# A change to a kernel

A Trainium2 kernel in Tile for eight cores. Each change is traced through the code before it is run; then its result is given, and at the end why.

## The inputs

From the reference program:

~~~python
kernel_name = 'mk_macaron_d1_jaxref_r4_bfa9d4'
~~~

The reference program's inputs, by name, type and shape, before any split over the cores:

~~~text
L0_attn_x: bfloat16 [8, 512, 256]
L0_attn_Wk: bfloat16 [256, 256]
L0_attn_Wq: bfloat16 [256, 256]
L0_attn_Wv: bfloat16 [256, 256]
L0_attn_Wo: bfloat16 [256, 256]
L0_attn_bo: bfloat16 [256]
L0_ffn_gate_w: bfloat16 [8, 256]
L0_ffn_shared_gate: bfloat16 [512, 256]
L0_ffn_shared_up: bfloat16 [512, 256]
L0_ffn_shared_down: bfloat16 [256, 512]
L0_ffn_r_gate: bfloat16 [8, 512, 256]
L0_ffn_r_up: bfloat16 [8, 512, 256]
L0_ffn_r_down: bfloat16 [8, 256, 512]
~~~

## The kernel

This version passes the check below.

~~~python
import contextlib
import concourse.bass as bass
import concourse.tile as tile
from concourse import mybir
from concourse.replica_groups import CoreAddress, get_dma_mask_from_physical, logical_to_physical_core_id
BF = mybir.dt.bfloat16
F16 = mybir.dt.float16
F32 = mybir.dt.float32
ALU = mybir.AluOpType
ACTF = mybir.ActivationFunctionType
AX = mybir.AxisListType
ALL = ("core_a", "core_b", "hbm")
CAP = 104, 128
def input_shard_spec():
    return {
        "L0_attn_x": (ALL, None, None),
        "L0_ffn_r_gate": (ALL, None, None),
        "L0_ffn_r_up": (ALL, None, None),
        "L0_ffn_r_down": (ALL, None, None),
    }
def A(t):
    return t[tuple(slice(None) for _ in t.shape)]
def bc(ap, dim, n):
    shape = list(ap.shape)
    shape[dim] = n
    return ap.broadcast_to(shape)
class K:
    def __init__(self, tc, ins, outs):
        self.tc, self.nc, self.ins, self.outs = tc, tc.nc, ins, outs
    def ps(self, shape, dt=F32, tag="ps"):
        self.n += 1
        return self.psum.tile(shape, dt, name=f"{tag}{self.n}", tag=tag, bufs={"ps": 6, "pv": 2}[tag])
    def sb(self, shape, dt, name, tag=None):
        return self.sbuf.tile(shape, dt, name=name, tag=tag or name)
    def consts(self):
        nc = self.nc
        sb = self.sb
        import numpy as np
        import ml_dtypes
        p = np.arange(128)
        cols = {}
        cols["idb"] = np.eye(128)
        cols["U"] = (p[:, None] < p[None, :]).astype(float)
        cols["ist"] = (p[:, None] % 64 == np.arange(64)[None]).astype(float)
        ist = cols.pop("ist")
        cols["i7"] = np.tile(7.0 * ist, (1, 4))
        row = np.arange(128) % 32
        ind = np.zeros((128, 128))
        ind[row == 0, :64] = -1.0
        ind[row == 1, 64:] = -1.0
        cols["ind"] = ind
        cols["pool16"] = (p[:, None] // 8 == np.arange(16)[None]) * 0.125
        half = (p[:, None] // 64 == np.arange(2)[None]).astype(float)
        cols["bones"] = np.repeat(half, 64, axis=1)
        cols["b32"] = np.repeat(half, 16, axis=1)
        def table(cols, npdt, dt, nm, eng):
            data = np.concatenate(list(cols.values()), axis=1).astype(npdt)
            t = sb([data.shape[0], data.shape[1]], dt, nm)
            eng.dma_start(out=t[:], in_=A(nc.inline_tensor(data, name="tab_" + nm)))
            o = 0
            for k, v in cols.items():
                setattr(self, k, t[:, o:o + v.shape[1]])
                o += v.shape[1]
        table({"idb": cols.pop("idb")}, ml_dtypes.bfloat16, BF, "cid", nc.sync)
        def later():
            fc = {}
            for C in set(CAP):
                fc[f"sid{C}"] = p[:, None] + float(C) * np.arange(8)[None]
            fc["rev8"] = np.tile(8.0 - np.arange(8)[None], (128, 4))
            fc["mask2"] = (p[:, None] % 32 // 16 == np.arange(2)[None]).astype(float)
            fc["i13"] = np.tile(13.0 / 15.0 * ist, (1, 4))
            table(fc, np.float32, F32, "cf32", nc.sync)
            self.rev8 = self.rev8.rearrange("p (a b) -> p a b", a=4)
            table(cols, ml_dtypes.bfloat16, BF, "cbf", nc.sync)
            for k in ("i13", "i7"):
                setattr(self, k, getattr(self, k).rearrange("p (a b) -> p a b", a=4))
            self.bones = self.bones.rearrange("p (a b) -> p a b", a=2)
            self.b32 = self.b32.rearrange("p (a b) -> p a b", a=2)
            hc = {"idh": np.eye(128), "iotas": np.tile(np.arange(1024.0)[None], (128, 1))}
            table(hc, np.float16, F16, "cf16", nc.sync)
        self.eps = sb([128, 1], F32, "eps")
        nc.vector.memset(self.eps[:], 1e-5)
        self.mhalf = sb([128, 4], F32, "mhalf")
        nc.vector.memset(self.mhalf[:], -0.5)
        self.ones = sb([128, 128], BF, "ones")
        nc.vector.memset(self.ones[:], 1.0)
        self.nones = sb([128, 128], BF, "nones")
        nc.vector.memset(self.nones[:], -1.0)
        self.onesh = sb([128, 128], F16, "onesh")
        nc.vector.memset(self.onesh[:], 1.0)
        return later
    def copy(self, eng, out, in_):
        if eng == "a":
            self.last_copy["a"] = self.nc.scalar.copy(out, in_)
        else:
            self.last_copy["d"] = self.nc.vector.tensor_copy(out, in_)
    def wpiece(self, pieces, out, nat, tag="ps"):
        nc = self.nc
        for i0 in range(0, len(pieces), 4):
            part = pieces[i0:i0 + 4]
            n = len(part) * 128
            pt = self.ps([128, n], BF, tag)
            for i, (m, a, j) in enumerate(part):
                nc.tensor.transpose(pt[:, i * 128:(i + 1) * 128], nat[m][:, a, j * 128:(j + 1) * 128], self.idb[:])
            self.copy("da"[i0 // 4 % 2], out[:, i0 * 128:i0 * 128 + n], pt[:])
    def layernorm(self, x, nm, engs, groups, pool=False, between=None):
        nc = self.nc
        st = self.sb([128, 4, 6], F32, nm + "st")
        mv = self.sb([128, 4, 2], F32, nm + "mv")
        rs = self.sb([128, 4], F32, nm + "rs")
        ln = self.sb([128, 4], F32, nm + "ln")
        nmr = self.sb([128, 4], F32, nm + "nmr")
        hi = self.sb([128, 4, 256], BF, nm + "hi")
        for k in groups:
            for c in k:
                nc.vector.bn_stats(st[:, c, :], x[c])
            for c in k:
                nc.vector.bn_aggr(mv[:, c, :], st[:, c, :])
            r = slice(k[0], k[-1] + 1)
            if pool:
                nc.vector.tensor_scalar(ln[:, r], mv[:, r, 1], 1e-5, None, ALU.add)
                last = nc.gpsimd.tensor_tensor(rs[:, r], ln[:, r], self.mhalf[:, r], ALU.pow)
            else:
                nc.scalar.activation(ln[:, r], mv[:, r, 1], ACTF.Ln, bias=self.eps[:])
                last = nc.scalar.activation(rs[:, r], ln[:, r], ACTF.Exp, scale=-0.5)
            with contextlib.ExitStack() as order:
                if between:
                    order.enter_context(self.tc.issue_after(between().ins))
                if any(engs[c] == "a" for c in k):
                    nc.vector.scalar_tensor_tensor(nmr[:, r], mv[:, r, 0], -1.0, rs[:, r], ALU.mult, ALU.mult)
                for c in k:
                    if engs[c] == "a":
                        self.normed = nc.scalar.activation(hi[:, c, :], x[c], ACTF.Identity, scale=rs[:, c:c + 1], bias=nmr[:, c:c + 1])
                    else:
                        nc.vector.tensor_scalar(hi[:, c, :], x[c], mv[:, c, 0:1], rs[:, c:c + 1], ALU.subtract, ALU.mult)
        return hi, rs, last
    def split(self, src, nm, shape, tags=(None, None)):
        hi, lo = self.sb(shape, BF, nm + "_h", tag=tags[0]), self.sb(shape, BF, nm + "_l", tag=tags[1])
        self.nc.vector.tensor_copy(A(hi), src)
        self.nc.vector.tensor_tensor(A(lo), src, A(hi), ALU.subtract)
        return hi, lo
    def gate_weights(self, gw):
        nc, sb = self.nc, self.sb
        sm = sb([8, 1], F32, "gsm")
        nc.vector.reduce_sum(sm[:], gw[:], AX.X)
        nc.vector.tensor_scalar(sm[:], sm[:], 1.0 / 256, None, ALU.mult)
        gc = sb([8, 256], F32, "gc")
        nc.vector.tensor_scalar(gc[:], gw[:], sm[:], None, ALU.subtract)
        parts = self.split(gc[:], "gc", [8, 256])
        gp = self.ps([128, 2, 2, 8], BF)
        self.gwT = sb([128, 2, 2, 8], BF, "gwT")
        for k in range(2):
            for h in range(2):
                nc.tensor.transpose(gp[:, k, h, :], parts[k][:, h * 128:(h + 1) * 128], self.idb[0:8, 0:8])
        nc.vector.tensor_copy(self.gwT[:], gp[:])
        self.gwTh = sb([128, 2, 2, 8], BF, "gwTh")
        nc.vector.tensor_copy(self.gwTh[:], gp[:].rearrange("p k h e -> p h k e"))
    def logits1(self, xT):
        lg = self.ps([128, 4, 8], tag="pv")
        for c in range(4):
            for k in range(4):
                self.nc.tensor.matmul(lg[:, c, :], xT[:, k % 2, c * 128:(c + 1) * 128], self.gwT[:, k // 2, k % 2, :], start=(k == 0), stop=(k == 3))
        return lg
    def wo_gate(self):
        nc, sb = self.nc, self.sb
        tp = self.ps([128, 2, 256], BF, "pv")
        for h in range(2):
            for d in range(2):
                nc.tensor.transpose(tp[:, h, d * 128:(d + 1) * 128], self.wo[:, d, h * 128:(h + 1) * 128], self.idb[:])
        woT = sb([128, 2, 256], BF, "woT")
        nc.scalar.copy(woT[:], tp[:])
        bp = self.ps([128, 2, 2], BF, "pv")
        for h in range(2):
            nc.tensor.transpose(bp[:, h, 0:1], self.bo[0:1, h * 128:(h + 1) * 128], self.idb[0:1, 0:1])
        boT = sb([128, 2], BF, "boT")
        nc.vector.tensor_copy(boT[:], bp[:, :, 0])
        gp = self.ps([128, 2, 8], tag="pv")
        for d in range(2):
            for k in range(4):
                nc.tensor.matmul(gp[:, d, :], woT[:, k % 2, d * 128:(d + 1) * 128], self.gwT[:, k // 2, k % 2, :], start=(k == 0), stop=(k == 3))
        self.wog = self.split(gp[:], "wog", [128, 2, 8])
        gb = self.ps([1, 8], tag="pv")
        for k in range(4):
            nc.tensor.matmul(gb[:], boT[:, k % 2:k % 2 + 1], self.gwT[:, k // 2, k % 2, :], start=(k == 0), stop=(k == 3))
        self.bog = self.split(gb[:], "bog", [1, 8])
    def logits_x1(self):
        nc = self.nc
        lg = self.ps([128, 5, 2, 8])
        for c in range(4):
            t = slice(c * 128, (c + 1) * 128)
            for h in range(2):
                nc.tensor.matmul(lg[:, c], self.x1T[0][:, h, t], self.gwTh[:, h], start=(h == 0), stop=False)
            for h in range(2):
                nc.tensor.matmul(lg[:, c, 0], self.x1T[1][:, h, t], self.gwT[:, 0, h, :], start=False, stop=(h == 1))
        for k in range(2):
            nc.tensor.matmul(lg[:, 4, 0], self.ones[0:1, :], self.bog[k][:], start=(k == 0), stop=(k == 1))
        self.lgx1 = self.sb([128, 4, 8], F32, "lgx1")
        lb = self.sb([128, 8], F32, "lgb")
        nc.vector.tensor_copy(lb[:], lg[:, 4, 0])
        nc.vector.tensor_tensor(self.lgx1[:], lg[:, 0:4, 1], bc(lb[:].unsqueeze(1), 1, 4), ALU.add)
        nc.vector.tensor_tensor(self.lgx1[:], lg[:, 0:4, 0], self.lgx1[:], ALU.add)
    def logits2(self, oT):
        lg = self.ps([128, 4, 8], tag="pv")
        nc = self.nc
        for c in range(4):
            t = slice(c * 128, (c + 1) * 128)
            terms = [(oT[:, d, t], w[:, d, :]) for w in self.wog for d in (1, 0)]
            for i, (l, r) in enumerate(terms):
                nc.tensor.matmul(lg[:, c, :], l, r, start=(i == 0), stop=(i == len(terms) - 1))
        out = self.sb([128, 4, 8], F32, "lg2")
        nc.vector.tensor_add(out[:], lg[:], self.lgx1[:])
        return out
    def warm(self, n):
        w = self.ps([128, 512], tag="pv")
        for i in range(n):
            self.nc.tensor.matmul(w[:], self.wall[0][:, 0, 0:128], self.wall[0][:, 0, 0:512], start=True, stop=True)
    def xtrans(self, xn, out, engs):
        nc = self.nc
        for h in range(2):
            pt = self.ps([128, 512], BF)
            for c in range(4):
                nc.tensor.transpose(pt[:, c * 128:(c + 1) * 128], xn[:, c, h * 128:(h + 1) * 128], self.idb[:])
            self.copy(engs[h], out[:, h, :], pt[:])
    def wg(self, W, h, f):
        return W[0][:, h * 512 + f * 128:h * 512 + (f + 1) * 128]
    def wu(self, W, h, f):
        if f < 3:
            return W[0][:, 1024 + h * 384 + f * 128:1024 + h * 384 + (f + 1) * 128]
        return W[1][:, h * 128:(h + 1) * 128]
    def wd(self, W, f):
        return W[1][:, 256 + f * 256:256 + (f + 1) * 256]
    def ffn(self, x, xs, nm, two_phase, logits, engs):
        nc, tc = self.nc, self.tc
        sb, ps = self.sb, self.ps
        PE = mybir.EngineType.PE
        C = CAP[0 if two_phase else 1]
        sid = getattr(self, f"sid{C}")
        with tc.manual_schedule(engines={PE}):
            route = {}
            def pick():
                lg = logits()
                mx = sb([128, 4], F32, "mx")
                nc.vector.reduce_max(mx[:], lg[:], AX.X)
                eq = sb([128, 4, 8], F32, "eq")
                nc.vector.tensor_tensor(eq[:], lg[:], bc(mx[:].unsqueeze(2), 2, 8), ALU.is_ge)
                nc.vector.tensor_mul(eq[:], eq[:], self.rev8[:])
                mc = sb([128, 4], F32, "mc")
                nc.vector.reduce_max(mc[:], eq[:], AX.X)
                oh = sb([128, 4, 8], BF, "oh")
                i = nc.vector.tensor_tensor(oh[:], eq[:], bc(mc[:].unsqueeze(2), 2, 8), ALU.is_equal)
                route.update(mx=mx, mc=mc, oh=oh, done=i)
                return i
            if two_phase:
                with tc.high_priority():
                    hi, rs, ex = self.layernorm(xs, "f", engs, [(0, 1, 2, 3)])
                    with tc.issue_after(self.evac.ins):
                        self.silu_table = nc.scalar.preload_act_table_set("silu_and_others")
                    pick()
            else:
                with tc.high_priority(), tc.issue_after(self.o_done.ins):
                    hi, rs, _ = self.layernorm(xs, "f", engs, [(0, 1, 2, 3)], pool=True, between=pick)
            pre = self.silu_table
            mx, mc, oh = route["mx"], route["mc"], route["oh"]
            with tc.high_priority():
                sc = sb([128, 4], F32, "sc")
                with tc.issue_after(route["done"].ins):
                    nc.vector.tensor_tensor(sc[:], mx[:], rs[:], ALU.mult)
                with tc.issue_after(pre.ins):
                    nc.scalar.activation(sc[:], sc[:], ACTF.Tanh, scale=0.5)
                nc.vector.tensor_scalar(sc[:], sc[:], 0.5, 0.5, ALU.mult, ALU.add)
            def ranks():
                rk = ps([128, 4, 8])
                for c in range(4):
                    nc.tensor.matmul(rk[:, c, :], self.U[:], oh[:, c, :], start=True, stop=(c == 0))
                    for c2 in range(c):
                        nc.tensor.matmul(rk[:, c, :], self.ones[:], oh[:, c2, :], start=False, stop=(c2 == c - 1))
                return rk
            if not two_phase:
                self.warm(6)
                with tc.high_priority():
                    rk = ranks()
                self.warm(4)
            hT = sb([128, 2, 512], BF, "fhT")
            with tc.high_priority():
                self.xtrans(hi, hT, "ad")
            if not two_phase:
                with tc.issue_after(self.last_copy["a"].ins):
                    for c in range(4):
                        nc.scalar.copy(x[:, c, :], xs[c])
            if two_phase:
                self.shared_weights(0)
            def shared_gu(f):
                g_, u_ = ps([128, 512]), ps([128, 512])
                for h in range(2):
                    nc.tensor.matmul(g_[:], self.wg(self.shw, h, f), hT[:, h, :], start=(h == 0), stop=(h == 1))
                for h in range(2):
                    nc.tensor.matmul(u_[:], self.wu(self.shw, h, f), hT[:, h, :], start=(h == 0), stop=(h == 1))
                return g_, u_
            sh = sb([128, 4, 512], BF, "sh")
            def shared_act(f, gu):
                sg = self.sbuf2.tile([128, 512], BF, name=f"ssg{f}{nm}", tag="ssg")
                with tc.issue_after(pre.ins):
                    nc.scalar.activation(sg[:], gu[0][:], ACTF.Silu)
                with tc.issue_after(placed.ins):
                    nc.vector.scalar_tensor_tensor(sh[:, f, :], gu[1][:], 0.5, sg[:], ALU.mult, ALU.mult)
            with tc.high_priority():
                if two_phase:
                    rk = ranks()
                t = sb([128, 4, 8], F32, "rkt")
                nc.vector.tensor_mul(t[:], rk[:], oh[:])
                rank = sb([128, 4], F32, "rank")
                nc.vector.reduce_sum(rank[:], t[:], AX.X)
                slot = sb([128, 4], F32, "slot")
                nc.vector.tensor_scalar(slot[:], mc[:], -float(C), 8.0 * C, ALU.mult, ALU.add)
                nc.vector.tensor_add(slot[:], slot[:], rank[:])
                ov = sb([128, 4], F32, "ov")
                nc.vector.tensor_scalar(ov[:], rank[:], float(C), None, ALU.is_ge)
                nc.vector.scalar_tensor_tensor(slot[:], ov[:], 4096.0, slot[:], ALU.mult, ALU.add)
                P = sb([128, 4, 1024], BF, "P", tag="big1")
                for c in range(4):
                    with contextlib.ExitStack() as order:
                        if not two_phase:
                            order.enter_context(tc.issue_after(self.last_copy["d"].ins))
                        placed = nc.vector.tensor_scalar(P[:, c, :8 * C], self.iotas[:, :8 * C], slot[:, c:c + 1], sc[:, c:c + 1], ALU.is_equal, ALU.mult)
            for f in range(4):
                if f == 2 and two_phase:
                    self.shared_weights(1)
                shared_act(f, shared_gu(f))
            PT = sb([128, 8, 512], BF, "PT", tag="big2")
            xsT = sb([128, 2, 1024], BF, "xsT")
            for hf in range(2):
                for h in range(2):
                    pp = ps([128, 4 * C])
                    r = slice(hf * 4 * C, (hf + 1) * 4 * C)
                    for c in range(4):
                        nc.tensor.matmul(pp[:], hi[:, c, h * 128:(h + 1) * 128], P[:, c, r], start=(c == 0), stop=(c == 3))
                    self.copy("da"[h], xsT[:, h, r], pp[:])
            dg = sb([128, 4, 128], F16, "dg")
            for c in range(4):
                nc.vector.tensor_scalar(dg[:, c, :], self.idh[:], slot[:, c:c + 1], None, ALU.mult)
            ovs = sb([128, 1], F32, "ovs")
            nc.vector.reduce_sum(ovs[:], ov[:], AX.X)
            ovb = sb([128, 1], BF, "ovb")
            nc.vector.tensor_copy(ovb[:], ovs[:])
            srow_p = ps([128, 512])
            for c in range(4):
                nc.tensor.matmul(srow_p[:, c * 128:(c + 1) * 128], self.onesh[:], dg[:, c, :], start=True, stop=True)
            srow = sb([128, 512], F16, "srow")
            nc.scalar.copy(srow[:], srow_p[:])
            ovp = ps([1, 1])
            nc.tensor.matmul(ovp[:], ovb[:], self.ones[:, 0:1], start=True, stop=True)
            ovi = sb([1, 1], mybir.dt.int32, "ovi")
            nc.vector.tensor_copy(ovi[:], ovp[:])
            ye = sb([128, 8, 256], BF, "ye")
            he = sb([128, 8, 512], BF, "he")
            sg = sb([128, 8, 512], BF, "sg")
            def W(e):
                return (self.wall[0][:, e, :], self.wall[1][:, e, :])
            def gu(p_, base, fn, e, fs):
                for i, f in enumerate(fs):
                    for h in range(2):
                        nc.tensor.matmul(p_[:, i * C:(i + 1) * C], fn(W(e), h, f), xsT[:, h, e * C:(e + 1) * C], start=(h == 0), stop=(h == 1))
            def silu(e, g_):
                with tc.issue_after(pre.ins):
                    nc.scalar.activation(sg[:, e, :4 * C], g_[:], ACTF.Silu)
            last = [None]
            def down(e):
                y_ = ps([C, 256])
                for f in range(4):
                    nc.tensor.matmul(y_[:], he[:, e, f * C:(f + 1) * C], self.wd(W(e), f), start=(f == 0), stop=(f == 3))
                last[0] = nc.scalar.copy(ye[:C, e, :], y_[:])
                nc.vector.tensor_scalar(PT[:C, e, :], srow[:C], sid[:C, e:e + 1], 0.5, ALU.is_equal, ALU.mult)
            if two_phase:
                for e in range(8):
                    g_ = ps([128, 4 * C])
                    gu(g_, 0, self.wg, e, range(4))
                    silu(e, g_)
                    u_ = ps([128, 3 * C])
                    gu(u_, 0, self.wu, e, range(3))
                    nc.vector.tensor_mul(he[:, e, :3 * C], u_[:], sg[:, e, :3 * C])
                for e in range(9):
                    if e < 8:
                        u_ = ps([128, C])
                        gu(u_, 0, self.wu, e, range(3, 4))
                        nc.vector.tensor_mul(he[:, e, 3 * C:4 * C], u_[:], sg[:, e, 3 * C:4 * C])
                    if e:
                        down(e - 1)
            else:
                for e in range(9):
                    if e < 8:
                        g_ = ps([128, 4 * C])
                        gu(g_, 0, self.wg, e, range(4))
                        silu(e, g_)
                        u_ = ps([128, 4 * C])
                        gu(u_, 0, self.wu, e, range(4))
                        nc.vector.tensor_mul(he[:, e, :4 * C], u_[:], sg[:, e, :4 * C])
                    if e:
                        down(e - 1)
            if two_phase:
                with tc.issue_after(last[0].ins):
                    nc.scalar.preload_act_table_set("natural_log_exp_and_others")
            self.overflow(ovi, ov, oh, sc, hi, x, pre, nm, two_phase)
            fin = [ps([128, 256])[:] for c in range(4)]
            for c in range(4):
                y_ = fin[c]
                for f in range(4):
                    nc.tensor.matmul(y_, sh[:, f, c * 128:(c + 1) * 128], self.wd(self.shw, f), start=(f == 0), stop=False)
                for e in range(8):
                    nc.tensor.matmul(y_, PT[:C, e, c * 128:(c + 1) * 128], ye[:C, e, :], start=False, stop=(e == 7 and not two_phase))
                if two_phase:
                    nc.tensor.matmul(y_, self.idb[:], x[:, c, :], start=False, stop=True)
                else:
                    nc.vector.tensor_add(self.xo[:, c, :], y_, x[:, c, :])
        return fin
    def overflow(self, ovi, ov, oh, sc, hi, x, pre, nm, restore):
        nc, tc = self.nc, self.tc
        sb, ps = self.sb, self.ps
        cnt = nc.values_load(ovi[0:1, 0:1], min_val=0, max_val=512)
        with tc.If(cnt > 0), tc.manual_schedule(engines={mybir.EngineType.Activation}):
            nc.scalar.preload_act_table_set("silu_and_others")
            xs = sb([128, 4, 256], BF, "ovxs")
            for c in range(4):
                nc.vector.tensor_scalar(xs[:, c, :], hi[:, c, :], sc[:, c:c + 1], None, ALU.mult)
            xT = sb([128, 2, 512], BF, "ovxT")
            self.xtrans(xs, xT, "da")
            m = sb([128, 4, 8], F32, "ovm")
            nc.vector.tensor_tensor(m[:], oh[:], bc(ov[:].unsqueeze(2), 2, 8), ALU.mult)
            nc.vector.tensor_scalar(m[:], m[:], 0.5, None, ALU.mult)
            with tc.For_i(0, 8) as e:
                W = [w[:, bass.ds(e, 1), :].rearrange("p a f -> p (a f)") for w in self.wall]
                me = sb([128, 4, 1], F32, "ovme")
                nc.vector.tensor_copy(me[:], m[:, :, bass.ds(e, 1)])
                h_ = sb([128, 4, 512], BF, "ovh", tag="xsT")
                for f in range(4):
                    g_, u_ = ps([128, 512]), ps([128, 512])
                    for h in range(2):
                        nc.tensor.matmul(g_[:], self.wg(W, h, f), xT[:, h, :], start=(h == 0), stop=(h == 1))
                    for h in range(2):
                        nc.tensor.matmul(u_[:], self.wu(W, h, f), xT[:, h, :], start=(h == 0), stop=(h == 1))
                    s_ = sb([128, 512], BF, "ovs_")
                    nc.scalar.activation(s_[:], g_[:], ACTF.Silu)
                    nc.vector.tensor_mul(h_[:, f, :], u_[:], s_[:])
                for c in range(4):
                    y_ = ps([128, 256])
                    for f in range(4):
                        nc.tensor.matmul(y_[:], h_[:, f, c * 128:(c + 1) * 128], self.wd(W, f), start=(f == 0), stop=(f == 3))
                    nc.vector.scalar_tensor_tensor(x[:, c, :], y_[:], me[:, c, :], x[:, c, :], ALU.mult, ALU.add)
            if restore:
                nc.scalar.preload_act_table_set("natural_log_exp_and_others")
    def attn(self, x1p):
        nc, tc = self.nc, self.tc
        sb, ps = self.sb, self.ps
        with tc.high_priority():
            xn, _, _ = self.layernorm(x1p, "a", "dada", [(0,), (1,), (2,), (3,)])
        with tc.manual_schedule(engines={mybir.EngineType.PE}):
            return self.attn_body(x1p, xn)
    def attn_body(self, x1p, xn):
        nc, tc = self.nc, self.tc
        sb, ps = self.sb, self.ps
        F = self.filler(x1p, xn)
        def warm(n):
            for i in range(n):
                nc.tensor.matmul(wbank[:], self.wall[0][:, 0, 0:128], self.wall[0][:, 0, 0:512], start=True, stop=True)
        wbank = ps([128, 512])
        self.wo_gate()
        warm(8)
        with tc.high_priority():
            xlp = ps([128, 2, 64], tag="pv")
            for h in range(2):
                for c in range(4):
                    nc.tensor.matmul(xlp[:, h, c * 16:(c + 1) * 16], xn[:, c, h * 128:(h + 1) * 128], self.pool16[:], start=True, stop=True)
            xlT = sb([128, 2, 64], BF, "xlT")
            nc.vector.tensor_copy(xlT[:], xlp[:])
        F["xnT"](0)
        warm(1)
        with tc.high_priority():
            qlp = ps([128, 2, 64], tag="pv")
            klp = ps([128, 2, 64], tag="pv")
            for dst, w in ((qlp, self.wq), (klp, self.wk)):
                for d in range(2):
                    for h in range(2):
                        nc.tensor.matmul(dst[:, d, :], w[:, h, d * 128:(d + 1) * 128], xlT[:, h, :], start=(h == 0), stop=(h == 1))
            QL = sb([128, 2, 2, 64], BF, "QL")
            KL = sb([128, 2, 2, 64], BF, "KL")
            for par in range(2):
                nc.vector.tensor_scalar(QL[:, :, par, :], qlp[:], self.mask2[:, par:par + 1], 0.25, ALU.mult, ALU.mult)
            klT = sb([128, 2, 64], BF, "klT")
            nc.scalar.copy(klT[:], klp[:])
        self.QL, self.KL, self.klT = QL, KL, klT
        F["xnT"](1)
        warm(2)
        with tc.high_priority():
            X, XT, XX, cc = [], [], [], []
            l2 = [ps([128, 2, 64], tag="pv" if g % 2 else "ps") for g in range(4)]
            for d in range(2):
                for g in range(4):
                    r = slice(32 * g, 32 * g + 32)
                    nc.tensor.matmul(l2[g][:, d, :], QL[r, d], klT[r, d, :], start=True, stop=True)
        F["KL"]()
        F["kT"](0)
        F["kT"](1)
        F["qT"](0)
        F["qT"](1)
        warm(2)
        with tc.high_priority():
            m2 = [sb([128, 4], F32, f"m2{G}") for G in range(2)]
            e2 = [sb([128, 4, 64], F32, f"e2{G}") for G in range(2)]
            r2 = [sb([128, 4], F32, f"r2{G}") for G in range(2)]
            for G in range(2):
                for gl in range(2):
                    nc.vector.reduce_max(m2[G][:, 2 * gl:2 * gl + 2], l2[2 * G + gl][:], AX.X, negate=True)
            for i in range(4):
                nc.scalar.activation(e2[0][:, i, :], l2[i // 2][:, i % 2, :], ACTF.Exp, bias=m2[0][:, i:i + 1], accum_out=r2[0][:, i:i + 1])
            for gl in range(2):
                i = slice(2 * gl, 2 * gl + 2)
                nc.vector.tensor_tensor(e2[1][:, i, :], l2[2 + gl][:], bc(m2[1][:, i].unsqueeze(2), 2, 64), ALU.add)
            nc.scalar.activation(e2[1][:], e2[1][:], ACTF.Exp)
            for G in range(2):
                if G:
                    nc.vector.reduce_sum(r2[1][:], e2[1][:], AX.X)
                nc.vector.reciprocal(r2[G][:], r2[G][:])
                XX.append(sb([128, 8, 64], BF, f"X{G}"))
                X.append(XX[G][:, 4:8])
                nc.vector.tensor_tensor(X[G], e2[G][:], bc(r2[G][:].unsqueeze(2), 2, 64), ALU.mult)
        def transposed(G):
            with tc.high_priority():
                xt = ps([128, 4, 64], BF, tag="pv")
                for i in range(4):
                    for par in range(2):
                        r = slice(par * 64, par * 64 + 64)
                        nc.tensor.transpose(xt[r, i, :], X[G][r, i, :], self.idb[r, r])
                XT.append(XX[G][:, 0:4])
                nc.scalar.copy(XT[G], xt[:])
                cs = ps([128, 4, 64], tag="pv")
                nc.tensor.matmul(cs[:], self.bones[:], X[G], start=True, stop=True)
                cm = sb([128, 4], F32, f"cm{G}")
                nc.vector.reduce_max(cm[:], cs[:], AX.X)
                nc.vector.reciprocal(cm[:], cm[:])
                cc.append(bc(cm[:].unsqueeze(2), 2, 64))
        def mm(out, l, rr):
            for i in range(4):
                for par in range(2):
                    r = slice(par * 64, par * 64 + 64)
                    m = nc.tensor.matmul(out[r, i, :], l[r, i, :], rr[r, i, :], start=True, stop=True)
            return m
        def mm2(out, *terms):
            for i in range(4):
                for j, (l, rr) in enumerate(terms):
                    for par in range(2):
                        r = slice(par * 64, par * 64 + 64)
                        m = nc.tensor.matmul(out[r, i, :], l[r, i, :], rr[r, i, :], start=(j == 0), stop=(j == len(terms) - 1))
            return m
        zy = XX
        tw = {}
        T = self.T
        def steps(G):
            for it in range(6):
                def tl(nm, n=1):
                    return self.sbuf2.tile([128, n * 4, 64], BF, name=f"{nm}{G}_{it}", tag=f"{nm}{G}")
                last = it == 5
                Am, B, H, AV, new = tl("A"), tl("B"), tl("H"), tl("AV", 2), tl("zy", 2)
                z, y = zy[G][:, 0:4], zy[G][:, 4:8]
                with tc.high_priority():
                    a = ps([128, 4, 64], tag="pv")
                    mm(a, XT[G], z)
                    if it == 0:
                        nc.vector.tensor_tensor(Am[:], a[:], cc[G], ALU.mult)
                    else:
                        nc.scalar.copy(Am[:], a[:])
                    nc.vector.tensor_tensor(B[:], Am[:], self.i7, ALU.subtract)
                    nc.gpsimd.tensor_tensor(H[:], Am[:], self.i13, ALU.subtract)
                yield
                if last:
                    ts = []
                    for k in range(3):
                        with tc.high_priority():
                            t = ps([128, 4, 16], tag="pv")
                            for i in range(4):
                                p = 4 * (i % 2) + 2 * G + i // 2
                                for j, (l, rr) in enumerate((((B, T["W"][:, p, :]),), ((Am, ts and ts[-1][:, i, :]),), ((H, T["W"][:, p, :]), (Am, ts and ts[-1][:, i, :])))[k]):
                                    for par in range(2):
                                        r = slice(par * 64, par * 64 + 64)
                                        nc.tensor.matmul(t[r, i, :], l[r, i, :], rr[r], start=(j == 0), stop=(j == 1 or k < 2))
                            ts.append(sb([128, 4, 16], BF, f"tw{G}{k}"))
                            nc.vector.tensor_scalar(ts[-1][:], t[:], 1.0 if k else 1.0 / 15.0, None, ALU.mult)
                        tw[G] = ts[-1]
                        yield
                    return
                with tc.high_priority():
                    b = ps([128, 8, 64], tag="pv")
                    mm(b[:, 4:8], Am, Am)
                    mm(b[:, 0:4], B, y)
                    nc.scalar.mul(AV[:], b[:], 15.0 ** -0.5)
                    V, A2 = AV[:, 0:4], AV[:, 4:8]
                yield
                with tc.high_priority():
                    c = ps([128, 8, 64], tag="pv")
                    mm2(c[:, 0:4], (y, H), (V, A2))
                    mm2(c[:, 4:8], (H, y), (A2, V))
                    if it == 0:
                        for j in range(2):
                            nc.vector.scalar_tensor_tensor(new[:, 4 * j:4 * j + 4], c[:, 4 * j:4 * j + 4], -3.75, cc[G], ALU.mult, ALU.mult)
                    elif G:
                        nc.vector.tensor_scalar(new[:], c[:], -3.75, None, ALU.mult)
                    else:
                        nc.scalar.mul(new[:], c[:], -3.75)
                    zy[G] = new
                yield
        run = [steps(G) for G in range(2)]
        transposed(0)
        F["v"](0)
        next(run[0])
        transposed(1)
        F["v"](2)
        gaps = {
            1: [("s3max", 0)], 3: [("x1t", 0, 0), ("warm", 1)], 4: [("x1t", 0, 1)], 5: [("warm", 2)], 6: [("x1t", 1, 0), ("warm", 1)],
            7: [("m3T", 0)], 8: [("s3max", 1)], 9: [("e3", 0, 0)], 10: [("x1t", 1, 1)], 11: [("e3", 0, 1)], 12: [("warm", 1)],
            14: [("m3T", 1)], 15: [("s1max", 0)], 16: [("e3", 1, 0)], 17: [("lg",)], 18: [("e3", 1, 1)],
            20: [("W", 0)], 21: [("m1T", 0)], 22: [("s1max", 1)], 23: [("e1", 0, 0)], 24: [("warm", 1)], 25: [("e1", 0, 1)], 26: [("warm", 1)],
            27: [("W", 1), ("warm", 1)], 28: [("m1T", 1)], 29: [("e1", 1, 0)], 30: [("e1", 1, 1)], 31: [("open", 0)], 32: [("den", 0)], 33: [("open", 1)], 34: [("den", 1)],
            35: [("open", 2)], 36: [("warm", 1)],
        }
        F["warm"] = warm
        x1h, x1l = T["x1"]
        xp = []
        def opened(c):
            xp.append(ps([128, 256]))
            for i, (l, r_) in enumerate(((self.idb, x1h[:, c, :]), (self.idb, x1l[:, c, :]), (self.ones, self.bo[:]))):
                nc.tensor.matmul(xp[c][:], l[:], r_, start=(i == 0), stop=False)
        F["open"] = opened
        for i in range(38):
            next(run[(i + 1) % 2], 0)
            for piece in gaps.get(i + 1, ()):
                F[piece[0]](*piece[1:])
        with tc.high_priority():
            Mb = self.Mb
            mp = ps([128, 8, 16], tag="pv")
            for G in range(2):
                for i in range(4):
                    p = 4 * (i % 2) + 2 * G + i // 2
                    for par in range(2):
                        r = slice(par * 64, par * 64 + 64)
                        nc.tensor.matmul(mp[r, p, :], zy[G][r, 4 + i, :], tw[G][r, i, :], start=True, stop=True)
            if not xp:
                opened(0)
            warm(2)
            for par in range(2):
                nc.vector.tensor_scalar(Mb[64 * par:64 * par + 64, :, par, :], mp[64 * par:64 * par + 64], -3.75, None, ALU.mult)
            oT = sb([128, 2, 512], BF, "oT")
            num = [ps([128, 512], tag="pv") for d in range(2)]
            for d in range(2):
                for g in range(4):
                    nc.tensor.matmul(num[d][g * 32:(g + 1) * 32, :], Mb[:, d * 4 + g], T["E1"][:, d * 4 + g, :], start=True, stop=True)
            for c in range(len(xp), 4):
                opened(c)
            for hf in range(2):
                t = slice(hf * 256, hf * 256 + 256)
                for d in range(2):
                    done = nc.vector.tensor_mul(oT[:, d, t], num[d][:, t], T["rden"][:, d, t])
            self.o_done = done
            for c in range(4):
                for d in range(2):
                    nc.tensor.matmul(xp[c][:], oT[:, d, c * 128:(c + 1) * 128], self.wo[:, d, :], start=False, stop=(d == 1))
        return xp, oT
    def filler(self, x1p, xn):
        nc, tc = self.nc, self.tc
        sb, ps = self.sb, self.ps
        T = self.T = {}
        x1h = sb([128, 4, 256], BF, "x1h", tag="sh")
        x1l = sb([128, 4, 256], BF, "x1l", tag="xsT")
        x1f = sb([128, 4, 256], F32, "x1f", tag="x2")
        T["x1"] = x1h, x1l
        for c in range(4):
            nc.scalar.copy(x1f[:, c, :], x1p[c])
            nc.gpsimd.tensor_copy(x1h[:, c, :], x1f[:, c, :])
            nc.gpsimd.tensor_tensor(x1l[:, c, :], x1f[:, c, :], x1h[:, c, :], ALU.subtract)
        xnT = sb([128, 2, 512], BF, "fhT")
        def xnt(h):
            pt = ps([128, 512], BF)
            for c in range(4):
                nc.tensor.transpose(pt[:, c * 128:(c + 1) * 128], xn[:, c, h * 128:(h + 1) * 128], self.idb[:])
            self.copy("ad"[h], xnT[:, h, :], pt[:])
        kT = sb([128, 2, 512], BF, "kT")
        qT = sb([128, 2, 512], BF, "qT")
        def kl():
            for par in range(2):
                nc.gpsimd.tensor_scalar(self.KL[:, :, par, :], self.klT[:], self.mask2[:, par:par + 1], None, ALU.mult)
        def proj(dst, w, d, scale):
            p_ = ps([128, 512])
            for h in range(2):
                nc.tensor.matmul(p_[:], w[:, h, d * 128:(d + 1) * 128], xnT[:, h, :], start=(h == 0), stop=(h == 1))
            nc.scalar.mul(dst[:, d, :], p_[:], scale)
        v = sb([128, 4, 8, 33], BF, "v")
        nc.gpsimd.memset(v[:, :, :, 32:33], 1.0)
        def s3max(d):
            bank = [ps([128, 512]) for g in range(4)]
            for g in range(4):
                r = slice(32 * g, 32 * g + 32)
                nc.tensor.matmul(bank[g][:], self.QL[r, d], kT[r, d, :], start=True, stop=True)
            for g in range(4):
                nc.vector.reduce_max(self.m3[:, d, g, 0:1], bank[g][:], AX.X)
        def s1max(d):
            bank = [ps([128, 4, 2, 64]) for g in range(4)]
            for c in range(4):
                for g in range(4):
                    r = slice(32 * g, 32 * g + 32)
                    nc.tensor.matmul(bank[g][:, c], qT[r, d, c * 128:(c + 1) * 128], self.KL[r, d], start=True, stop=True)
            for g in range(4):
                nc.vector.reduce_max(self.m1[:, :, d, g, 0:2], bank[g][:], AX.X)
        E3 = sb([128, 4, 8, 128], BF, "E3", tag="big1")
        E1 = sb([128, 8, 512], BF, "E1", tag="big2")
        m3T = sb([128, 2, 128], BF, "m3T")
        m1T = sb([128, 2, 512], BF, "m1T")
        rden = sb([128, 2, 512], F32, "rden", tag="ye")
        T["E1"], T["rden"] = E1, rden
        def m3t(d):
            m3p = ps([128, 128], BF)
            nc.tensor.transpose(m3p[:], self.m3[:, d].rearrange("p a b -> p (a b)"), self.idb[:])
            nc.scalar.copy(m3T[:, d], m3p[:])
        def e3(d, k):
            gs = (2 * k, 2 * k + 1)
            bank = {g: ps([128, 4, 128]) for g in gs}
            for c in range(4):
                for g in gs:
                    r = slice(32 * g, 32 * g + 32)
                    nc.tensor.matmul(bank[g][:, c, :], self.nones[r, :], m3T[r, d, :], start=True, stop=False)
                for g in gs:
                    r = slice(32 * g, 32 * g + 32)
                    nc.tensor.matmul(bank[g][:, c, :], kT[r, d, c * 128:(c + 1) * 128], self.QL[r, d], start=False, stop=True)
            for g in gs:
                nc.scalar.activation(E3[:, :, d * 4 + g, :], bank[g][:], ACTF.Exp)
        def m1t(d):
            m1p = ps([128, 512], BF)
            for c in range(4):
                nc.tensor.transpose(m1p[:, c * 128:(c + 1) * 128], self.m1[:, c, d].rearrange("p a b -> p (a b)"), self.idb[:])
            nc.vector.tensor_copy(m1T[:, d, :], m1p[:])
        def e1(d, k):
            gs = (2 * k, 2 * k + 1)
            bank = {g: ps([128, 512]) for g in gs}
            for g in gs:
                r = slice(32 * g, 32 * g + 32)
                nc.tensor.matmul(bank[g][:], self.KL[r, d], qT[r, d, :], start=True, stop=False)
            for g in gs:
                r = slice(32 * g, 32 * g + 32)
                nc.tensor.matmul(bank[g][:], self.ind[r, :], m1T[r, d, :], start=False, stop=True)
            for g in gs:
                nc.scalar.activation(E1[:, d * 4 + g, :], bank[g][:], ACTF.Exp)
        def vproj(c0):
            p_ = ps([128, 2, 8, 32])
            for c in range(2):
                for h in range(2):
                    nc.tensor.matmul(p_[:, c], xnT[:, h, (c0 + c) * 128:(c0 + c + 1) * 128], self.wv[:, h, :], start=(h == 0), stop=(h == 1))
            nc.scalar.copy(v[:, c0:c0 + 2, :, 0:32], p_[:])
        def den(d):
            dn = ps([128, 512])
            for g in range(4):
                nc.tensor.matmul(dn[g * 32:(g + 1) * 32, :], self.b32[:], E1[:, d * 4 + g, :], start=True, stop=True)
            nc.scalar.activation(rden[:, d, :], dn[:], ACTF.Ln)
            ex = nc.scalar.activation(rden[:, d, :], rden[:, d, :], ACTF.Exp, scale=-1.0)
            if d == 1:
                with tc.issue_after(ex.ins):
                    self.silu_table = nc.scalar.preload_act_table_set("silu_and_others")
        self.x1T = [sb([128, 2, 512], BF, "x1hT", tag="xT"), sb([128, 2, 512], BF, "x1lT", tag="x")]
        def x1t(i, h):
            pt = ps([128, 512], BF)
            for c in range(4):
                nc.tensor.transpose(pt[:, c * 128:(c + 1) * 128], (x1h, x1l)[i][:, c, h * 128:(h + 1) * 128], self.idb[:])
            nc.scalar.copy(self.x1T[i][:, h, :], pt[:])
        rw = sb([128, 8, 1], F32, "rw")
        T["W"] = sb([128, 8, 16], BF, "Wst")
        def values(d):
            wp = ps([128, 4, 33])
            k = slice(4 * d, 4 * d + 4)
            for p in range(4):
                for c in range(4):
                    nc.tensor.matmul(wp[:, p, :], E3[:, c, 4 * d + p, :], v[:, c, 4 * d + p, :], start=(c == 0), stop=(c == 3))
            nc.vector.reciprocal(rw[:, k], wp[:, :, 32:33])
            for par in range(2):
                r = slice(par * 64, par * 64 + 64)
                nc.vector.tensor_tensor(T["W"][r, k], wp[r, :, par * 16:par * 16 + 16], bc(rw[r, k], 2, 16), ALU.mult)
        return {"xnT": xnt, "KL": kl, "kT": lambda d: proj(kT, self.wk, d, 1.0), "qT": lambda d: proj(qT, self.wq, d, 0.25),
                "v": vproj, "s3max": s3max, "s1max": s1max, "m3T": m3t, "e3": e3, "m1T": m1t, "e1": e1, "W": values,
                "den": den, "x1t": x1t, "lg": self.logits_x1}
    def run(self):
        tc, nc, ins = self.tc, self.nc, self.ins
        self.n, self.last_copy = 0, {}
        groups = [list(range(8))]
        with tc.sbuf_pool(name="sbuf", bufs=1) as self.sbuf, tc.sbuf_pool(name="sbuf2", bufs=2) as self.sbuf2, \
                tc.psum_pool(name="psum", bufs=4) as self.psum:
            sb = self.sb
            later = self.consts()
            own, shn = {}, {}
            every = sb([128, 8, 4, 256], BF, "every")
            nc.gpsimd.memset(every[:, 6:8], 0.0)
            def load(d, pre, k, a, eng, key):
                i = ("gate", "up", "down").index(k) + (3 if d is shn else 0)
                d[k] = every[:, i].rearrange("p c f -> p (c f)").rearrange("p (a f) -> p a f", a=a)
                eng.dma_start(out=d[k], in_=A(ins[key]).flatten().rearrange("(a p f) -> p a f", a=a, p=128))
            gw = sb([8, 256], BF, "gw")
            load(own, "own", "gate", 4, nc.scalar, "L0_ffn_r_gate")
            nc.sync.dma_start(out=gw[:], in_=ins["L0_ffn_gate_w"][:, :])
            x = sb([128, 4, 256], BF, "x")
            nc.sync.dma_start(out=x[:], in_=A(ins["L0_attn_x"]).flatten().rearrange("(c p f) -> p c f", c=4, p=128))
            load(own, "own", "up", 4, nc.scalar, "L0_ffn_r_up")
            load(own, "own", "down", 2, nc.sync, "L0_ffn_r_down")
            for k in ("o",):
                t = sb([128, 2, 256], BF, "w" + k)
                setattr(self, "w" + k, t)
                nc.sync.dma_start(out=t[:], in_=A(ins["L0_attn_W" + k]).flatten().rearrange("(a p f) -> p a f", a=2, p=128))
            self.bo = sb([128, 256], BF, "bo")
            nc.gpsimd.memset(self.bo[:], 0.0)
            nc.sync.dma_start(out=self.bo[0:1, :], in_=A(ins["L0_attn_bo"]).unsqueeze(0))
            later()
            load(shn, "shn", "gate", 4, nc.scalar, "L0_ffn_shared_gate")
            load(shn, "shn", "up", 4, nc.sync, "L0_ffn_shared_up")
            load(shn, "shn", "down", 2, nc.scalar, "L0_ffn_shared_down")
            for k in ("q", "k", "v"):
                t = sb([128, 2, 256], BF, "w" + k)
                setattr(self, "w" + k, t)
                nc.sync.dma_start(out=t[:], in_=A(ins["L0_attn_W" + k]).flatten().rearrange("(a p f) -> p a f", a=2, p=128))
            self.m3 = sb([128, 2, 4, 32], BF, "m3")
            self.m1 = sb([128, 4, 2, 4, 32], BF, "m1")
            self.Mb = sb([128, 8, 2, 16], BF, "Mb")
            for t in (self.m3, self.m1, self.Mb):
                nc.gpsimd.memset(A(t), 0.0)
            nc.scalar.preload_act_table_set("natural_log_exp_and_others")
            wown = [sb([128, n], BF, f"wown{i}") for i, n in enumerate((1792, 1280))]
            self.wall = [sb([128, 8, n], BF, f"wall{i}") for i, n in enumerate((1792, 1280))]
            self.shw = [sb([128, n], BF, f"shw{i}") for i, n in enumerate((1792, 1280))]
            pa = [("gate", a, j) for j in range(2) for a in range(4)] + [("up", a, j) for j in range(2) for a in range(3)]
            pb = [("up", 3, j) for j in range(2)] + [("down", a, j) for j in range(4) for a in range(2)]
            PE = mybir.EngineType.PE
            with tc.manual_schedule(engines={PE}):
                self.wpiece(pa, wown[0], own)
                with tc.high_priority():
                    self.gate_weights(gw)
                self.wpiece(pb, wown[1], own)
                with tc.collective(replica_groups=groups, shared_outs=[self.wall[0][:], self.wall[1][:]], sems=2) as cc:
                    for i in range(2):
                        cc.remote_dma_broadcast_einops(self.wall[i][:], wown[i][:], remote_sem=cc.sems[i], repeat="R p f -> S p R f")
                    for i in range(2):
                        cc.wait_inc(cc.sems[i], 16, acquire=[self.wall[i][:]])
                xT = sb([128, 2, 512], BF, "xT")
                self.xtrans(x, xT, "da")
                self.evac = self.last_copy["a"]
            def shared_weights(i):
                self.wpiece((pa, pb)[i], self.shw[i], shn)
            self.shared_weights = shared_weights
            self.xo = sb([128, 4, 256], BF, "xo")
            x1p = self.ffn(x, [x[:, c, :] for c in range(4)], "f1", True, lambda: self.logits1(xT), "dada")
            x2p, oT = self.attn(x1p)
            x2 = sb([128, 4, 256], F32, "x2")
            self.ffn(x2, [t[:] for t in x2p], "f2", False, lambda: self.logits2(oT), "dada")
            self.send(every, self.xo, groups)
    def send(self, every, xo, groups):
        tc, nc = self.tc, self.nc
        out = self.outs[0]
        with tc.collective(replica_groups=groups, shared_outs=[every[:]], sems=4) as cc:
            for c in range(4):
                for arm in tc.SwitchCoreId([mybir.EngineType.Pool]):
                    r = arm.logical % 8
                    if r == 0:
                        n = 0
                        for s in range(1, 8):
                            n += bin(self.route(arm, s, 0)[2]).count("1")
                        cc.wait_inc(cc.sems[c], n, acquire=[every[:, :, c, :]])
                        if c == 0:
                            cc.wait_entry_barrier(synchronizes=[every[:]])
                    else:
                        pid, rid, mask = self.route(arm, r, 0)
                        cc.remote_dma(every[:, r, c, :], xo[:, c, :], remote_sem=cc.sems[c], pid=pid, routing_id=rid, dma_engine_mask=mask)
                nc.scalar.dma_start(out=out[0, c * 128:(c + 1) * 128, :], in_=xo[:, c, :])
                nc.sync.dma_start(out=out[1:8, c * 128:(c + 1) * 128, :].rearrange("r p f -> p r f"), in_=every[:, 1:8, c, :])
    def route(self, arm, src, dst):
        base = arm.logical - arm.logical % 8
        a = logical_to_physical_core_id(base + src, arm.node_id_4)
        b = logical_to_physical_core_id(base + dst, arm.node_id_4)
        to = CoreAddress.from_physical(b)
        return to.pnc, to.rid, get_dma_mask_from_physical(a, b)
def kernel(tc, ins, outs):
    K(tc, ins, outs).run()
~~~

## The check

Each version is built for the chip and then run in the instruction-level simulator with its race detector on. The run must end, and the outputs must be finite and agree with the reference within bounds. A version can fail by a data race, a semaphore race, a deadlock, NaN or inf, wrong values, a read of memory that it has not written, or a refusal by the build. The simulator fills memory that was never written with NaN and refuses most reads of bytes that still belong to an earlier tile. Tile gives a tile its slot at its first write; tiles of one tag take their slots in the order in which the code first writes them, while other ready work may be reordered; a deadlock over slots is found when the kernel is built.

## Change 1, to the kernel above

~~~diff
--- before.py
+++ after.py
@@ -364,6 +364,12 @@
                 with tc.issue_after(pre.ins):
                     nc.scalar.activation(sg[:, e, :4 * C], g_[:], ACTF.Silu)
             last = [None]
+            fin = []
+            def shared_down(c):
+                y_ = ps([128, 256])[:]
+                fin.append(y_)
+                for f in range(4):
+                    nc.tensor.matmul(y_, sh[:, f, c * 128:(c + 1) * 128], self.wd(self.shw, f), start=(f == 0), stop=False)
             def down(e):
                 y_ = ps([C, 256])
                 for f in range(4):
@@ -383,6 +389,9 @@
                         u_ = ps([128, C])
                         gu(u_, 0, self.wu, e, range(3, 4))
                         nc.vector.tensor_mul(he[:, e, 3 * C:4 * C], u_[:], sg[:, e, 3 * C:4 * C])
+                    if e == 8:
+                        shared_down(0)
+                        shared_down(1)
                     if e:
                         down(e - 1)
             else:
@@ -394,17 +403,19 @@
                         u_ = ps([128, 4 * C])
                         gu(u_, 0, self.wu, e, range(4))
                         nc.vector.tensor_mul(he[:, e, :4 * C], u_[:], sg[:, e, :4 * C])
+                    if e == 8:
+                        shared_down(0)
+                        shared_down(1)
                     if e:
                         down(e - 1)
             if two_phase:
                 with tc.issue_after(last[0].ins):
                     nc.scalar.preload_act_table_set("natural_log_exp_and_others")
             self.overflow(ovi, ov, oh, sc, hi, x, pre, nm, two_phase)
-            fin = [ps([128, 256])[:] for c in range(4)]
-            for c in range(4):
+            for c in range(4):
+                if c > 1:
+                    shared_down(c)
                 y_ = fin[c]
-                for f in range(4):
-                    nc.tensor.matmul(y_, sh[:, f, c * 128:(c + 1) * 128], self.wd(self.shw, f), start=(f == 0), stop=False)
                 for e in range(8):
                     nc.tensor.matmul(y_, PT[:C, e, c * 128:(c + 1) * 128], ye[:C, e, :], start=False, stop=(e == 7 and not two_phase))
                 if two_phase:
@@ -431,8 +442,8 @@
                 me = sb([128, 4, 1], F32, "ovme")
                 nc.vector.tensor_copy(me[:], m[:, :, bass.ds(e, 1)])
                 h_ = sb([128, 4, 512], BF, "ovh", tag="xsT")
+                g_, u_ = ps([128, 512]), ps([128, 512])
                 for f in range(4):
-                    g_, u_ = ps([128, 512]), ps([128, 512])
                     for h in range(2):
                         nc.tensor.matmul(g_[:], self.wg(W, h, f), xT[:, h, :], start=(h == 0), stop=(h == 1))
                     for h in range(2):
@@ -441,7 +452,7 @@
                     nc.scalar.activation(s_[:], g_[:], ACTF.Silu)
                     nc.vector.tensor_mul(h_[:, f, :], u_[:], s_[:])
                 for c in range(4):
-                    y_ = ps([128, 256])
+                    y_ = ps([128, 256], tag="pv")
                     for f in range(4):
                         nc.tensor.matmul(y_[:], h_[:, f, c * 128:(c + 1) * 128], self.wd(W, f), start=(f == 0), stop=(f == 3))
                     nc.vector.scalar_tensor_tensor(x[:, c, :], y_[:], me[:, c, :], x[:, c, :], ALU.mult, ALU.add)
~~~

### Trace

1. The hunks, in order.
 - Hunk 1: adds `fin = []` and `shared_down(c)`, which takes one "ps" tile [128, 256] F32, appends its AP, and issues four matmuls from `sh` and `self.shw`, with `start` at f == 0 and no stop.
 - Hunk 2 (two-phase branch): at e == 8, `shared_down(0)` and `shared_down(1)` run before `down(7)`.
 - Hunk 3 (other branch): the same two calls at e == 8. After `overflow`, the list of four "ps" tiles goes; `shared_down` runs for c = 2, 3 only, and the in-loop shared matmuls are removed.
 - Hunk 4 (`overflow`): `g_, u_` move above the f loop, so there is one pair per trip of `For_i`.
 - Hunk 5 (`overflow`): `y_` goes from tag "ps" to tag "pv".

2. Names and indices of `fin`. The calls come in the order 0, 1, then c = 2 calls `shared_down(2)` before `y_ = fin[c]`, then c = 3. So `fin[0]` to `fin[3]` match their token groups. At c = 0, `y_ = fin[0]` was appended at e == 8 in whichever branch ran. Each branch makes the calls once, since `range(9)` reaches 8 once. `return fin` still hands four APs to `attn` and to nobody in f2. The removed line also stored APs through `[:]`, and the new one does so too; `x1p[c]` is used as an AP. The names hold.

3. Are the operands of the early matmuls written? `sh[:, f, ...]` is written by `shared_act(f, shared_gu(f))` for f = 0..3, which stands before `PT` is created. `self.wd(self.shw, f)` reads `shw[1]` columns 256 to 1279. In f1 these come from `self.shared_weights(1)` at f == 2; in f2 they remain from f1. All writers precede e == 8 in the code, so Tile records the read-after-write. Stationary is [128, 128] BF, moving [128, 256] BF, output 256 fp32 columns: 1 KiB, inside one bank. Legal for TensorE.

4. Is the sum still the same? For c = 0: four shared terms (f == 0 with start), then eight `PT`/`ye` terms with `start=False`. In f1 the identity term closes the group with `stop=True`; in f2 e == 7 closes it. Nothing is added twice, because the shared loop in the final section was removed. For c = 2 and 3 the order is unchanged.

5. Two groups now stay open while other matmuls start groups: `down(7)`, and `xtrans`, `g_`, `u_`, `y_` in `overflow`. Could a start clear their bits? The Trainium skill's PSUM page gives the clear as the whole 2 KiB bank on the written quadrants, with no effect on other banks. PSUM tiles are padded to a bank, and a live tile keeps its slot until its last accessor, which for `fin[0]` is the copy or add after the group ends. The new starts therefore hit other banks. A transpose clears its own bank's bits too, again a different bank. No partial sum is lost.

6. Slot count for "ps", 6 slots, around e == 8 in f1. Before it, the PE order at e = 7 is `u_` (7), then `down(6)` with `y_`. `u_` is freed by the `tensor_mul`, `y_` by `nc.scalar.copy(ye...)`. Then `fin[0]`, `fin[1]`, and `y_` of `down(7)`. Even with the last `u_` and `y_` still unread, that is 2 + 2 + 1 = 5. Would any release wait on something behind the new matmuls on PE? The mul needs `sg[:, 7]` and `u_`, both earlier; the copy needs only its matmuls. No cycle. In f2, trip 7 has `g_`, `u_`, and `y_` of `down(6)`, then trip 8 the three tiles: 6 at most, and the first three drain by ScalarE and VectorE work that depends only on earlier PE work.

7. Slots inside `overflow`. Held from outside: `fin[0]`, `fin[1]`. Left: 4. `xtrans` takes two `pt`, each freed by its copy. The loop takes `g_` and `u_`. Even if none were freed before the next, 2 + 2 + 2 = 6, so it fits. `y_` now uses "pv", four per trip over 2 slots, each freed by its `scalar_tensor_tensor` into `x`. Is a "pv" tile held from outside? In f1 the earlier users are `logits1`'s `lg`, read by `reduce_max` and `is_ge`; in f2, the last ones before the branch are `num` (read by the `oT` multiplies), `lg`, and the `w` tiles of `self.warm`, which have no reader. All end well before the branch, and attention's "pv" tiles come later in code. A [128, 256] F32 tile fits the bank.

8. After the branch: `fin[2]` and `fin[3]` need two more "ps" slots, 4 in all. The branch's own tiles are over. In f1 the four stay until `layernorm` and the `x1f` copies in `filler` read them, as the earlier list also did; `wbank` makes 5. The attention code then sees the same four live tiles as before.

9. Reuse of one `g_`/`u_` pair over f = 0..3. Trip f = 0: matmuls write `g_`, `u_`; `Silu` reads `g_` into `s_`; the mul reads `u_` and `s_`. Trip f = 1: the `start=True` matmul onto `g_` is a write after that read. Is it ordered? It is one tile with a recorded history, so Tile adds PE's wait on ScalarE, and for `u_` on VectorE. The same applies at f = 3. Across `For_i` trips the back edge is a full barrier by default. PE write against ScalarE read of one bank, which the PSUM page calls a collision when simultaneous, is kept apart by that same dependency. `h_[:, f, :]` is still filled for each f before the c loop reads it.

10. Does the early read of `sh` clash with `overflow` storage? Its tags are "ovxs", "ovxT", "ovm", "ovme", "xsT", "ovs_"; none is "sh". `h_` takes "xsT", whose last readers are the `gu` matmuls, unchanged. `x` is altered inside the branch and read afterwards by `self.idb[:]` times `x[:, c, :]` or by the final add, both still behind `overflow`. So an overflow contribution is not missed by the early start, which touches only the shared part.

11. Can a group spanning an `If` go wrong in semaphores? Before the branch PE wrote `fin[0]`; after it PE writes it again. No other engine touches it between. The accumulation stays on one in-order engine: the TensorE page says MATMULs start and complete in program order. No wait on `fin[0]` is needed inside the loop whose back edge resets semaphores. `last[0]` is still the copy of `down(7)`, so the table preload stays behind it.

12. Weighing. The riskiest new access is the pair of open accumulations in two "ps" slots held over `down(7)` and the whole `overflow` branch. It is closed by the slot sum of step 7 (2 held, at most 4 more, thanks to the hoisted `g_, u_` and the "pv" `y_`) and by the per-bank clear of step 5. Some doubt remains over how the builder handles a tile open across a conditional, but no printed line fails. The forecast is a pass.

Verdict before the run: it passes the check (chance of passing: 87 in 100).

### Result

The version passed the check.

## Why change 1 passed

A near version deadlocked:

~~~text
concourse.bass_interp.DeadlockException: Deadlock detected!
Tile ps70_721 (needed by I-711, BassTileConditionalBlock from kernel.py::430) is waiting for a slot of tag 'ps' of pool 'psum' (bufs=6); only 2 of that tag's slots are held (by ps67_679, ps68_684), but this control-flow block can't start until as many are free as its body uses.
If the tiles on a line above must be live at the same time, raise bufs= for their tag or give some of them another tag.
Core 0, ins I-813, InstMatmult from kernel.py::420 deadlocked waiting for instruction I-711, BassTileConditionalBlock from kernel.py::430 to start in instruction I-813
[cut]
~~~

From that version to this one:

~~~diff
--- before.py
+++ after.py
@@ -443,6 +443,6 @@
                 nc.vector.tensor_copy(me[:], m[:, :, bass.ds(e, 1)])
                 h_ = sb([128, 4, 512], BF, "ovh", tag="xsT")
+                g_, u_ = ps([128, 512]), ps([128, 512])
                 for f in range(4):
-                    g_, u_ = ps([128, 512]), ps([128, 512])
                     for h in range(2):
                         nc.tensor.matmul(g_[:], self.wg(W, h, f), xT[:, h, :], start=(h == 0), stop=(h == 1))
@@ -453,5 +453,5 @@
                     nc.vector.tensor_mul(h_[:, f, :], u_[:], s_[:])
                 for c in range(4):
-                    y_ = ps([128, 256])
+                    y_ = ps([128, 256], tag="pv")
                     for f in range(4):
                         nc.tensor.matmul(y_[:], h_[:, f, c * 128:(c + 1) * 128], self.wd(W, f), start=(f == 0), stop=(f == 3))
~~~

The risk is that two accumulators, `fin[0]` and `fin[1]`, now hold "ps" slots across the whole `tc.If(cnt > 0)` block, because the token matmuls that finish them come after it. By the message, the block "can't start until as many are free as its body uses". With 6 slots and 2 held, 4 are left.

The near version stopped there: only `ps67_679` and `ps68_684` held slots, yet the block waited. Its lines took `g_, u_` inside `for f in range(4)` and every `y_` from "ps", and since 4 slots were free and the block still could not start, by the message the body counted for more than 4. A later matmul on a held tile waited for the block to start, and the block waited for a slot that stays held until this matmul and the later accesses of its tile are done: a cycle found over slots.

Here `g_, u_ = ps([128, 512]), ps([128, 512])` stands before the f loop and `y_ = ps([128, 256], tag="pv")` uses the other tag. The body's "ps" tiles are two `pt` of `xtrans` plus `g_` and `u_`: at most 4, which fits beside 2. The "pv" tag has 2 slots and nothing holds one across the block. The slot rule comes from the message; how the builder counts a body's need is not printed. The sums survive because a start clears bits only in its own bank, as the Trainium skill's PSUM page states.

The trace in hindsight. The forecast was right. Step 7 decided it, with 2 held plus at most 4 more, credited to the hoisted pair and the "pv" tag; it did not state that the whole block reserves its slots before starting, which the message supplies.

Step 8 holds, with its 5 read as an upper count: the `x1f` copies may free some of the four before `wbank` gets its slot.

Step 12's doubt over "a tile open across a conditional" is settled for the build and simulator; a chip was not run. Step 11 rested partly on unprinted loop semaphore handling. The result does not show whether `cnt` was above 0 on any core, so it does not settle whether the branch body and its loop ran correctly.

To carry over. When a change keeps PSUM tiles open across a Tile conditional, add the tiles held outside to the most slots of that tag the block's body can use, loops included, and compare with `bufs`.
